# A change to a kernel

A Trainium2 kernel in raw Bass. Each change is traced through the code before it is run; then its result is given, and at the end why.

## The inputs

From the reference program:

~~~python
kernel_name = 'mk_xattn_seq_d2_seqx_r4_08a0d3'
~~~

The reference program's inputs, by name, type and shape:

~~~text
x: float32 [16, 512, 256]
ctx_768: float32 [16, 64, 192]
L0_xattn_Wqkv: float32 [256, 768]
L0_xattn_Wproj_sa: float32 [256, 256]
L0_xattn_bproj_sa: float32 [256]
L0_xattn_g1: float32 [256]
L0_xattn_b1: float32 [256]
L0_xattn_Wq_ca: float32 [256, 256]
L0_xattn_Wkv_ca: float32 [192, 512]
L0_xattn_Wproj_ca: float32 [256, 256]
L0_xattn_bproj_ca: float32 [256]
L0_xattn_g2: float32 [256]
L0_xattn_b2: float32 [256]
L0_xattn_Wff1: float32 [256, 1024]
L0_xattn_bff1: float32 [1024]
L0_xattn_Wff2: float32 [1024, 256]
L0_xattn_bff2: float32 [256]
L0_xattn_g3: float32 [256]
L0_xattn_b3: float32 [256]
L1_xattn_W_proj: float32 [192, 256]
L1_xattn_b_proj: float32 [256]
L1_xattn_g_state: float32 [256]
L1_xattn_beta_state: float32 [256]
L1_xattn_g_input: float32 [256]
L1_xattn_beta_input: float32 [256]
L1_xattn_g_out: float32 [256]
L1_xattn_beta_out: float32 [256]
L1_xattn_W_u: float32 [512, 256]
L1_xattn_b_u: float32 [256]
L1_xattn_W_r: float32 [512, 256]
L1_xattn_b_r: float32 [256]
L1_xattn_W_n: float32 [512, 256]
L1_xattn_b_n: float32 [256]
~~~

## The kernel

This version passes the check below. Parts that the changes do not touch are left out, as marked.

~~~python
import concourse.bass as bass
from concourse import mybir
from contextlib import ExitStack
def build(nc, x, ctx_768, l0_wqkv, l0_wproj_sa, l0_bproj_sa, l0_g1, l0_b1, l0_wq_ca, l0_wkv_ca, l0_wproj_ca,
          l0_bproj_ca, l0_g2, l0_b2, l0_wff1, l0_bff1, l0_wff2, l0_bff2, l0_g3, l0_b3, l1_w_proj, l1_b_proj,
          l1_g_state, l1_beta_state, l1_g_input, l1_beta_input, l1_g_out, l1_beta_out, l1_w_u, l1_b_u, l1_w_r,
          l1_b_r, l1_w_n, l1_b_n, out):
    f32 = mybir.dt.float32
    f32r = mybir.dt.float32r
    bf16 = mybir.dt.bfloat16
    ALU = mybir.AluOpType
    ACT = mybir.ActivationFunctionType
    AX = mybir.AxisListType
    B, T, D = x.shape
    C, DC = ctx_768.shape[1:]
    DFF = l0_wff1.shape[1]
    P = 128
    H = 16
    DH = D // H
    NT = T // P
    NF = D // P
    NFF = DFF // P
    NC = 2
    CK = [P, DC - P]
    HG = 4
    NG = H // HG
    NP = H // 2
    QW = 32
    EPS = 1e-5
    ATT_SCALE = float(DH) ** -0.5
    ROUTE_SCALE = float(D) ** -0.5
    MASKED = -1e30
    SA_K = 3 * DH
    SA_KM = SA_K + 2
    CA_K = 6 * DH
    CA_KM = CA_K + 4
    es = ExitStack()
    with es:
        def sb(name, shape, dt=f32):
            return es.enter_context(nc.sbuf_tensor(name, shape, dt))
        def sb_over(name, shape, dt, name2, shape2, dt2):
            with nc.sbuf_tensor(name, shape, dt) as first:
# ... lines 43 to 45 left out
        wproj_sa = sb("wproj_sa", [P, NG // 2, D])
        wproj_ca = sb("wproj_ca", [P, NG // 2, D])
# ... lines 48 to 51 left out
        wff2_hi = sb("wff2_hi", [P, NFF, D], f32r)
        wff2_lo = sb("wff2_lo", [P, NFF, D], f32r)
        wtok = sb("wtok", [P, NC, D])
        w_u = sb("w_u", [P, 2 * NF, D])
        w_r = sb("w_r", [P, 2 * NF, D])
        w_n = sb("w_n", [P, 2 * NF, D])
        COLS = ["g1", "b1", "g2", "b2", "g3", "b3", "g_state", "beta_state", "g_input", "beta_input",
                "btok", "b_u", "b_r", "b_n"]
        cols_dram = [l0_g1, l0_b1, l0_g2, l0_b2, l0_g3, l0_b3, l1_g_state, l1_beta_state, l1_g_input,
                     l1_beta_input, l1_b_proj, l1_b_u, l1_b_r, l1_b_n]
        cols = sb("cols", [P, len(COLS), NF])
        bff1 = sb("bff1", [P, NFF])
        half_bias = sb("half_bias", [P, 2, NF])
        bproj_sa_row = sb("bproj_sa_row", [P, D])
        bproj_ca_row = sb("bproj_ca_row", [P, D])
        bff2_row = sb("bff2_row", [P, D])
        btok_row = sb("btok_row", [P, D])
        gout_row = sb("gout_row", [P, D])
        bout_row = sb("bout_row", [P, D])
        def col(name, f):
            return cols[:, COLS.index(name), f:f + 1]
# ... lines 73 to 79 stand in the diff
        NORMS = ("ln1", "ln2", "ln3", "psn", "inn", "fin")
        stats_of = sb("stats", [P, len(NORMS), NT, 6])
        mv_of = sb("mv", [P, len(NORMS), NT, 2])
        ve_of = sb("ve", [P, len(NORMS), NT])
        rstd_of = sb("rstd", [P, len(NORMS), NT])
        xh = sb("xh", [P, NT, D])
        x_ln = xh
        hT_a = sb("hT_a", [P, NF, T])
        hidden_sb = hT_a
        psnT = hT_a
        hT = sb("hT", [P, NF, T])
        h3_parts, weighed_sb = sb_over("h3_parts", [P, 2, NF, T], f32r, "weighed_sb", [P, 2, 2, T], f32)
        h3_hi, h3_lo = h3_parts[:, 0], h3_parts[:, 1]
        parts = sb("parts", [P, 2, NF, T], f32r)
        part_hi, part_lo = parts[:, 0, :, :], parts[:, 1, :, :]
        att2T = part_hi.bitcast(f32)
        q_st = sb("q_st", [P, NP, T], f32r)
        k_st = sb("k_st", [P, NP, T], f32r)
        q2_st = sb("q2_st", [P, NP, T], f32r)
        gT_lo = q2_st
        v_sa = sb("v_sa", [P, NT, H, QW])
        negm = sb("negm", [P, NT, H])
        negm2 = sb("negm2", [P, NT, H])
        nm2 = sb("nm2", [P, NT, 2, H], f32r)
        nmT = sb("nmT", [2 * H, T], f32r)
        gT_hi, probs = sb_over("gT_hi", [P, NFF, T], f32r, "probs", [P, 2, HG, T], f32)
        ff_f32 = probs[:, :, :, :].rearrange("p w f t -> p w (f t)")
        turned, packed = weighed_sb[:, 0], weighed_sb[:, 1]
        inv = sb("inv", [P, T // QW])
        attT = sb("attT", [P, NG // 2, T])
        ctx_sb = sb("ctx_sb", [P, DC])
        ctxT = sb("ctxT", [P, NC, P])
        k2_hi = sb("k2_hi", [P, NF, C], f32r)
        k2_lo = sb("k2_lo", [P, NF, C], f32r)
        k2_st = sb("k2_st", [P, NP, 2 * C], f32r)
        v_ca = sb("v_ca", [P, NP, 2 * QW])
        tokT = sb("tokT", [P, NF, C])
        tok = sb("tok", [P, D])
        rmax = sb("rmax", [P, 2 * NT])
        rden = sb("rden", [P, 2 * NT])
        route = turned[:, 0, 0:NT * C].rearrange("p (t c) -> p t c", c=C)
        routeT = turned[:, 0, NT * C:NT * C + 2 * P].rearrange("p (i c) -> p i c", c=P)
        gates = sb("gates", [P, 4, NF, T])
# ... lines 123 to 126 left out
        d_q = nc.dram_tensor("d_q", [2, D, T], f32, kind="Internal").ap()
        d_k = nc.dram_tensor("d_k", [2, D, T], f32, kind="Internal").ap()
        d_q2 = nc.dram_tensor("d_q2", [2, D, T], f32, kind="Internal").ap()
        d_k2 = nc.dram_tensor("d_k2", [2, D, C], f32, kind="Internal").ap()
        bank = [es.enter_context(nc.psum_tensor(f"bank{k}", [P, 512], f32)) for k in range(3)]
        acc = [es.enter_context(nc.psum_tensor("acc0", [P, 512], f32))]
        wide = [es.enter_context(nc.psum_tensor(f"wide{k}", [P, 2, 512], f32)) for k in range(2)]
        MAX_UNITS = []
        for qb in range(NT):
            per = T // ((qb + 1) * P)
            MAX_UNITS += [(qb, h, per) for h in range(0, H, 2 * per)]
        ST_UNITS = [(g, kb, pr) for g in range(NG) for kb in range(NT) for pr in range(2)]
# ... lines 139 to 141 left out
        NS = NG * NT
        NMAX = len(MAX_UNITS)
        def attend(lo, hi):
            steps = []
            for st in range(lo, hi):
                steps += [("A", "st", st)] if st < NS else []
                steps += [("A", "pv", st - 1)] if st else []
                if st and st % NT == 0:
                    steps += [("A", "norm", st // NT - 1)]
# ... lines 151 to 164 left out
        at = 0
# ... lines 166 to 172 left out
        for text, more in (("Bpsn_stat BxT", 2), ("Broute", 2), ("Bpsn_norm", 1), ("BpsnT", 1), ("BrouteT", 1),
                           ("Brouted Bra.0 Binn_stat", 1), ("Bra.1 Binn_norm", 1), ("BinnT Aload_x", 1), ("Brb.0", 1),
                           ("Brb.1", 1), ("Bu.0", 1), ("Bu.1", 1)):
# ... lines 176 to 185 left out
        PER, S = {}, {}
        def sem(name, per):
            PER[name] = per
            S[name] = es.enter_context(nc.semaphore(name))
        def n(name, b, c):
            j, off = b
            assert off * PER[name] + c > 0, "a wait for nothing"
            return j * PER[name] + (off * PER[name] + c)
        for ln in NORMS:
            sem(f"{ln}_var", NT + 1)
            sem(f"{ln}_rstd", 1)
            sem(f"{ln}_norm", NT)
        for name, per in [
            ("x_in", 16), ("x_res_in", 16), ("ctx_in", 32),
            ("h1", NF), ("h2", NF), ("h3", NF), ("psn_done", NF), ("inn_done", NF), ("xT_done", NF),
            ("q_hi_done", NF), ("k_hi_done", NF), ("q_lo_done", NF), ("k_lo_done", NF),
            ("q_hi_out", 16 * NF), ("q_lo_out", 16 * NF), ("k_hi_out", 16 * NF), ("k_lo_out", 16 * NF),
            ("q2_hi_out", 16 * NF), ("q2_lo_out", 16 * NF), ("k2_hi_out", 16), ("k2_lo_out", 16),
            ("q_stacked", 16 * 6), ("k_stacked", 16 * 6), ("q2_stacked", 16 * 6), ("k2_stacked", 16 * 12),
            ("v_done", 2), ("ctxT_done", 1), ("k2_hi_done", 1), ("k2_lo_done", 1), ("v2_done", 2),
# ... lines 206 to 212 stand in the diff
            ("exp2_done", NP // 2), ("pv2_turned", NG), ("sum2_inv", NG), ("pv2_divided", NG),
            ("att2_done", NG // 2), ("x2_done", 2),
            ("x_biased", 1), ("x1b_done", 1), ("x2b_done", 1), ("h3_hi_done", NF), ("h3_lo_done", NF),
            ("gelu_done", NFF), ("gelu_hi", NFF), ("gelu_lo", NFF), ("x3_done", NT),
            ("rmax_done", 1), ("rbias_done", 1), ("rexp_done", NT), ("rtotal_done", 1), ("rden_done", 1),
            ("routeT_done", 1), ("routed_done", NT), ("tr_done", NF), ("tu_done", NF), ("rp_done", NF),
            ("cand_done", NF), ("diff_done", NF), ("step_done", NF), ("new_done", NF), ("gained", 1),
            ("y_done", 1),
        ]:
            sem(name, per)
        sem("y_stored", 16)
        sem("y_left", 1)
        BANK_OF = {
            "ln1T": [(("ln1T", f), ("h1", f + 1)) for f in range(NF)],
            "q": [(("q", f), ("q_lo_done", f + 1)) for f in range(NF)],
            "k": [(("k", f), ("k_lo_done", f + 1)) for f in range(NF)],
            "negm": [(("negmT", 0), ("nmT_done", 1))],
            "ctxT": [(("ctxT", 0), ("ctxT_done", 1))],
# ... lines 231 to 244 left out
            "new": [(("new", i), ("fin_norm", 2 * i + 2)) for i in range(2)],
        }
        for g in range(NG):
# ... lines 248 to 259 left out
        ACC_OF = {("pv", NT * g): [(("pv", g), ("pv_turned", g + 1))] for g in range(NG)}
        ACC_OF["ra", 0] = [(("r", 0), ("tr_done", 1))]
        WIDE_OF = {("max", u): [(("max", u), ("max_done", u + 1))] for u in range(len(MAX_UNITS))}
        WIDE_OF.update({("st", st): [(("st", u), ("exp_done", u + 1)) for u in (2 * st, 2 * st + 1)]
                        for st in range(NS)})
        WIDE_OF.update({("max2", t): [(("max2", t), ("max2_done", t + 1))] for t in range(NT)})
        WIDE_OF.update({("st2", u): [(("st2", u), ("exp2_done", u + 1))] for u in range(NP // 2)})
        BY_STEPS = {("pv", g): ("pv_used", NT * (g + 1)) for g in range(NG)}
# ... lines 268 to 270 left out
        for ring, tiles, of in (("bank", bank, BANK_OF), ("acc", acc, ACC_OF), ("wide", wide, WIDE_OF)):
# ... lines 272 to 321 left out
        def outs_batch(now, b, use):
            if use == "q2":
                return now.batch("P"), 0
            if use == "q":
                return (now.batch("B"), 1) if now.phase not in ("fill0", "fill1") else (None, 0)
            return b, 1
        def run(eng, now, steps):
            for phase, (_, order) in PHASES.items():
                now.phase = phase
                if phase == "loop":
                    for now.j in range(B - 3):
                        for stage, name, i in order:
                            if name in steps:
                                steps[name](now.batch(stage), i)
                    now.j = 0
                else:
                    for stage, name, i in order:
                        if name in steps:
                            steps[name](now.batch(stage), i)
        first_in = es.enter_context(nc.semaphore("first_in"))
        w_in = es.enter_context(nc.semaphore("w_in"))
        prepared = es.enter_context(nc.semaphore("prepared"))
# ... lines 344 to 350 stand in the diff
        x_v = x.rearrange("b (t p) d -> b p t d", p=P)
        out_v = out.rearrange("b (t p) d -> b p t d", p=P)
        @block.sync
        def _(sp):
            loads = {first_in: 0, w_in: 0}
            def load(dst, src, arrived=w_in):
                loads[arrived] += 16
                sp.dma_start(dst, src).then_inc(arrived, 16)
            load(wqkv[:, :, :], l0_wqkv.rearrange("(f p) n -> p f n", p=P), first_in)
            sp.dma_start(x_ln[:, :, :], x_v[0]).then_inc(S["x_in"], 16)
            with nc.allow_non_contiguous_dma(reason="vectors over features, once"):
                for i, v in enumerate(cols_dram):
                    load(cols[:, i, :], v.rearrange("(f p) -> p f", p=P), first_in)
                load(bff1[:, :], l0_bff1.rearrange("(f p) -> p f", p=P), first_in)
            assert loads[first_in] == N_FIRST
            def load_rest(b, _):
                if now.phase != "fill0":
                    return
                for row, v in ((bproj_sa_row, l0_bproj_sa), (bproj_ca_row, l0_bproj_ca), (bff2_row, l0_bff2),
# ... lines 370 to 379 left out
                for dst, w in ((wproj_sa, l0_wproj_sa), (wproj_ca, l0_wproj_ca)):
                    wv = w.rearrange("(q e j d) n -> e j d q n", e=2, j=HG, d=DH)
                    for j in range(HG):
                        for e in range(2):
                            row = j * QW + e * DH
                            load(dst[row:row + DH, :, :], wv[e, j])
# ... lines 386 to 400 left out
            def load_x(b, _):
# ... lines 402 to 404 left out
                sp.dma_start(xs[:, :, :], x_v[b[0] + b[1]]).then_inc(S["x_res_in"], 16)
# ... lines 406 to 412 left out
            def stack(b, name, dram, slots, dst, base_odd):
                for p in range(2):
# ... lines 415 to 417 left out
                    src = dram[p].rearrange("(m e d) t -> e d m t", e=2, d=DH)
                    for slot in range(3):
                        if slots[slot] == p:
                            for e in range(2):
                                row = e * base_odd + slot
                                sp.dma_start(dst[row:row + 3 * DH - slot:3, :, :].bitcast(f32), src[e])\
# ... lines 424 to 426 left out
            def stack_a(b, _):
                if now.phase != "fill0":
                    sp.wait_ge(S["exp_done"], n("exp_done", b, 0))
                stack(b, "q", d_q, Q_SLOTS, q_st, P // 2)
                stack(b, "k", d_k, K_SLOTS, k_st, P // 2)
# ... lines 432 to 436 left out
            def stack_k2(b, _):
                for p, part in enumerate(("hi", "lo")):
                    out_sem = f"k2_{part}_out"
                    sp.wait_ge(S[out_sem], n(out_sem, b, 16))
                    src = d_k2[p].rearrange("(m e d) c -> e d m c", e=2, d=DH)
                    for slot, of in enumerate((1, 0, 0)):
                        if of == p:
                            for e in range(2):
                                row = e * 3 * DH + slot
                                for half in range(2):
                                    heads = slice(4 * half, 4 * half + 4)
                                    sp.dma_start(k2_st[row:row + 3 * DH - slot:3, heads, e * C:e * C + C].bitcast(f32),
                                                 src[e][:, heads, :]).then_inc(S["k2_stacked"], 16)
            def maxima(b, ready, done, dst, row_of):
                sp.wait_ge(S[ready], n(ready, b, 1))
                for part in range(4):
                    row = row_of(part)
                    sp.dma_start(dst[row:row + 1, :, :].bitcast(f32), nmT[part * NP:part * NP + NP, :].bitcast(f32))\
                      .then_inc(S[done], 16)
            run(sp, now, {
                "load_p": load_p, "load_ctx": load_ctx, "load_x": load_x, "load_rest": load_rest,
                "q": lambda b, _: parts_out(b, "q", d_q),
                "k": lambda b, _: parts_out(b, "k", d_k),
                "q2": lambda b, _: parts_out(b, "q2", d_q2),
                "stack": stack_a, "k2": k2_out, "k2_stack": stack_k2,
                "stack2": lambda b, _: stack(b, "q2", d_q2, Q_SLOTS, q2_st, 3 * DH),
                "negm": lambda b, _: maxima(b, "nmT_done", "max_stacked", q_st, lambda p: p // 2 * 64 + SA_K + p % 2),
                "negm2": lambda b, _: maxima(b, "nmT2_done", "max2_stacked", q2_st, lambda p: CA_K + p),
# ... lines 465 to 471 stand in the diff
            pool.affine_select(out=ident[:, :], in_=ident[:, :], compare_op=ALU.not_equal, fill=1.0, base=0,
                               pattern=[[-1, P]], channel_multiplier=1).then_inc(consts, 1)
            pool.affine_select(out=ident_bf[:, :], in_=ident_bf[:, :], compare_op=ALU.not_equal, fill=1.0, base=0,
# ... lines 475 to 482 stand in the diff
                k = NORMS.index(ln)
                def step(b, _):
                    pool.wait_ge(S[f"{ln}_var"], n(f"{ln}_var", b, NT + 1))
                    pool.tensor_tensor(rstd_of[:, k, :], ve_of[:, k, :], neg_half[:, :], ALU.pow)\
                        .then_inc(S[f"{ln}_rstd"], 1)
                return step
            def bias(tile, row, ready, count, done):
                def step(b, _):
                    pool.wait_ge(S[ready], n(ready, b, count))
                    for t in range(NT):
                        last = pool.tensor_tensor(tile[:, t, :], tile[:, t, :], row[:, :], ALU.add)
                    last.then_inc(S[done], 1)
                return step
            def finish(b, _):
                pool.wait_ge(S["fin_norm"], n("fin_norm", b, NT))
                for t in range(NT):
                    last = pool.tensor_tensor(y_sb[:, t, :], y_sb[:, t, :], gout_row[:, :], ALU.mult)
                last.then_inc(S["gained"], 1)
                pool.wait_ge(S["gained"], n("gained", b, 1))
                for t in range(NT):
                    last = pool.tensor_tensor(y_sb[:, t, :], y_sb[:, t, :], bout_row[:, :], ALU.add)
                last.then_inc(S["y_done"], 1)
                pool.wait_ge(S["y_done"], n("y_done", b, 1))
# ... lines 506 to 515 stand in the diff
            act.wait_ge(first_in, N_FIRST)
            act.wait_ge(consts_dve, N_CONST_DVE)
            act.wait_ge(consts, N_CONST)
            now = Now()
            def turned(use, dst, done, gain, bias):
                def step(b, _):
                    for f in range(NF):
                        ps = full(act, now, (use, f))
                        act.activation(dst[:, f, :], ps[:, :], ACT.Identity, scale=col(gain, f), bias=col(bias, f))\
                           .then_inc(S[done], 1)
                return step
            def turned_high(b, _):
                for f in range(NF):
                    ps = full(act, now, ("ln3T", f))
                    for dst, done in ((hT, "h3"), (h3_hi, "h3_hi_done")):
                        act.activation(dst[:, f, :], ps[:, :], ACT.Identity, scale=col("g3", f), bias=col("b3", f))\
                           .then_inc(S[done], 1)
            def high(use, before):
                def step(b, _):
                    for f in range(NF):
                        ps = full(act, now, (use, f))
                        ob, own = outs_batch(now, b, use)
                        if ob is not None and f == 0:
                            act.wait_ge(S[f"{before}_lo_done"], n(f"{before}_lo_done", ob, own * NF))
                            act.wait_ge(S[f"{before}_hi_out"], n(f"{before}_hi_out", ob, own * 16 * NF))
                        act.activation(part_hi[:, f, :], ps[:, :], ACT.Copy).then_inc(S[f"{use}_hi_done"], 1)
                return step
            def values(b, i):
                ps = full(act, now, ("v", i))
                for t in range(2):
                    last = act.activation(v_sa[:, 2 * i + t, :, 0:DH],
                                          ps[:, t * D:t * D + D].rearrange("p (h d) -> p h d", h=H), ACT.Copy)
                last.then_inc(S["v_done"], 1)
            def ctx_turned(b, _):
                ps = full(act, now, ("ctxT", 0))
                act.activation(ctxT[:, 0, :], ps[:, 0:P], ACT.Copy)
                act.activation(ctxT[0:CK[1], 1, :], ps[0:CK[1], P:2 * P], ACT.Copy).then_inc(S["ctxT_done"], 1)
            def keys2_high(b, _):
                ps = full(act, now, ("k2", 0))
                act.activation(k2_hi[:, :, :], ps[:, 0:NF * C].rearrange("p (f c) -> p f c", f=NF), ACT.Copy)\
                   .then_inc(S["k2_hi_done"], 1)
            def values2(b, _):
                ps = full(act, now, ("v2", 0))
                for e in range(2):
                    rows = slice(e * C, e * C + C)
                    act.activation(v_ca[rows, :, e * QW:e * QW + DH],
                                   ps[rows, 0:D].rearrange("p (t e d) -> p e t d", e=2, d=DH)[:, e], ACT.Copy)\
                       .then_inc(S["v2_done"], 1)
            def tokens_turned(b, _):
                ps = full(act, now, ("tokT", 0))
                for f in range(NF):
                    act.activation(tokT[:, f, :], ps[:, f * C:f * C + C], ACT.Identity, bias=col("btok", f))\
                       .then_inc(S["tokT_done"], 1)
            def maxima(use, done):
                def step(b, _):
                    ps = full(act, now, (use, 0))
                    act.activation(nmT[:, :], ps[0:2 * H, :], ACT.Copy).then_inc(S[done], 1)
                return step
            def exps(b, st):
                kb = st % NT
                if st == 0 and now.phase == "fill1":
                    act.wait_ge(prepared, N_PREPARED)
                for pr in range(2):
                    ps = full(act, now, ("st", 2 * st + pr))
                    if st >= 2:
                        act.wait_ge(S["pv_used"], n("pv_used", b, st - 1))
                    act.activation(probs[:, st % 2, 2 * pr:2 * pr + 2, kb * P:T], ps[:, :, 0:T - kb * P], ACT.Exp,
                                   scale=ATT_SCALE).then_inc(S["exp_done"], 1)
# ... lines 584 to 589 left out
            def gelu(b, f):
# ... lines 591 to 593 left out
                act.activation(hidden_sb[:, f % 2, :], ps[:, :], ACT.Gelu, bias=bff1[:, f:f + 1])\
                   .then_inc(S["gelu_done"], 1)
                act.activation(gT_hi[:, f, :], ps[:, :], ACT.Gelu, bias=bff1[:, f:f + 1]).then_inc(S["gelu_hi"], 1)
# ... lines 597 to 600 left out
            def route_exps(b, _):
                ps = full(act, now, ("route", 0))
                act.wait_ge(S["rbias_done"], n("rbias_done", b, 1))
                for t in range(NT):
                    act.activation(route[:, t, :], ps[:, t * C:t * C + C], ACT.Exp, bias=rmax[:, NT + t:NT + t + 1],
# ... lines 606 to 610 left out
            def gate(i, use, dst, done):
                def step(b, f):
                    ps = full(act, now, (use, f))
                    act.activation(dst[:, f, :], ps[:, :], ACT.Tanh, scale=0.5, bias=half_bias[:, i, f:f + 1])\
                       .then_inc(S[done], 1)
                return step
            def candidate(b, f):
                ps = full(act, now, ("n", f))
                act.activation(cand[:, f, :], ps[:, :], ACT.Tanh, bias=col("b_n", f)).then_inc(S["cand_done"], 1)
            run(act, now, {
                "ln1T": turned("ln1T", hT_a, "h1", "g1", "b1"),
                "q": high("q", "q2"), "k": high("k", "q"), "q2": high("q2", "k"),
                "v": values, "ctxT": ctx_turned, "k2": keys2_high, "v2": values2, "tokT": tokens_turned,
                "ln2T": turned("ln2T", hT, "h2", "g2", "b2"),
                "ln3T": turned_high,
                "psnT": turned("psnT", psnT, "psn_done", "g_state", "beta_state"),
                "innT": turned("innT", hT, "inn_done", "g_input", "beta_input"),
                "negm": maxima("negmT", "nmT_done"), "negm2": maxima("negm2T", "nmT2_done"),
                "st": exps, "st2": exps2,
                "ff1": gelu, "xT": state_turned, "route": route_exps, "routeT": route_turned,
                "rb": gate(0, "r", t_r, "tr_done"), "u": gate(1, "u", t_u, "tu_done"), "n": candidate,
            })
        @block.vector
        def _(dve):
            dve.memset(k_st[:, :, :].bitcast(f32), 1.0).then_inc(consts_dve, 1)
            dve.memset(k2_st[:, :, :].bitcast(f32), 0.0).then_inc(consts_dve, 1)
            dve.wait_ge(consts_dve, 2)
            dve.memset(k2_st[CA_K:CA_K + 2, :, 0:C].bitcast(f32), 1.0).then_inc(consts_dve, 1)
            dve.memset(k2_st[CA_K:CA_KM, :, C:2 * C].bitcast(f32), 1.0).then_inc(consts_dve, 1)
            dve.wait_ge(consts_dve, 4)
            dve.memset(k2_st[CA_K:CA_K + 2, :, C:2 * C].bitcast(f32), 0.0).then_inc(consts_dve, 1)
            dve.wait_ge(zeroed, N_ZERO)
            dve.memset(v_sa[:, :, :, DH:DH + 1], 1.0).then_inc(consts_dve, 1)
            dve.memset(v_ca[0:C, :, DH:DH + 1], 1.0).then_inc(consts_dve, 1)
            dve.memset(v_ca[C:2 * C, :, QW + DH:QW + DH + 1], 1.0).then_inc(consts_dve, 1)
            dve.wait_ge(first_in, N_FIRST)
            dve.tensor_scalar(half_bias[:, 0, :], cols[:, COLS.index("b_r"), :], 0.5, None, ALU.mult)\
               .then_inc(consts_dve, 1)
            dve.tensor_scalar(half_bias[:, 1, :], cols[:, COLS.index("b_u"), :], 0.5, None, ALU.mult)\
               .then_inc(consts_dve, 1)
            now = Now()
            def new_state(t):
                _, k, _, _ = PLACE[now.phase, ("new", t // 2)]
                return bank[k][:, (t % 2) * D:(t % 2) * D + D]
            def stat(ln, src, ready=None):
                k = NORMS.index(ln)
                stats, mv, ve = stats_of[:, k], mv_of[:, k], ve_of[:, k]
                def step(b, _):
                    if ready is not None:
                        dve.wait_ge(S[ready[0]], n(ready[0], b, ready[1]))
                    for t in range(NT):
                        if ln == "fin" and t % 2 == 0:
                            full(dve, now, ("new", t // 2))
                        dve.bn_stats(stats[:, t, :], src(t))
# ... lines 665 to 699 left out
            def maximum(b, u):
                qb, h, per = MAX_UNITS[u]
                w = (qb + 1) * P
                ps = full(dve, now, ("max", u))
                dve.tensor_reduce(negm[:, qb, h:h + 2 * per].rearrange("p (m e) -> p e m", e=2),
                                  ps[:, :, 0:per * w].rearrange("p a (h w) -> p a h w", w=w), AX.X, ALU.max,
# ... lines 706 to 721 left out
            def normalise(use, turned, packed, att, names):
                blocked, inverted, divided, done = names
                blocks = turned.rearrange("p (t r) -> p t r", r=QW)
                pairs = packed.rearrange("p (t e r) -> p e t r", e=2, r=DH)
                def step(b, g):
# ... lines 727 to 731 left out
                    dve.reciprocal(inv[:, :], blocks[:, :, DH]).then_inc(S[inverted], 1)
# ... lines 733 to 735 left out
                    dve.tensor_tensor(pairs[:, g % 2], blocks[:, :, 0:DH],
                                      inv[:, :].unsqueeze(2).to_broadcast([P, T // QW, DH]), ALU.mult)\
# ... lines 738 to 744 left out
            def residual(use, src, biased, done):
                def step(b, i):
# ... lines 747 to 749 left out
                    dve.tensor_tensor(xs[:, 2 * i:2 * i + 2, :], ps[:, :].rearrange("p (t d) -> p t d", t=2),
                                      src[:, 2 * i:2 * i + 2, :], ALU.add).then_inc(S[done], 1)
                return step
            def hidden_residual(b, t):
                if t == 0:
                    dve.wait_ge(S["x2b_done"], n("x2b_done", b, 1))
                ps = full(dve, now, ("ff2", t))
                dve.tensor_tensor(xs[:, t, :], ps[:, 0:D], xs[:, t, :], ALU.add).then_inc(S["x3_done"], 1)
# ... lines 758 to 811 left out
            run(dve, now, {
                "ln1_stat": stat("ln1", of(x_ln), ("x_in", 16)), "ln1_norm": norm("ln1", of(x_ln), x_ln),
                "ln2_stat": stat("ln2", of(xs), ("x1_done", 2)), "ln2_norm": norm("ln2", of(xs), xh),
                "ln3_stat": stat("ln3", of(xs), ("x2_done", 2)), "ln3_norm": norm("ln3", of(xs), xh),
                "psn_stat": stat("psn", of(xs), ("x3_done", NT)), "psn_norm": norm("psn", of(xs), xh),
                "inn_stat": stat("inn", of(routed), ("routed_done", NT)), "inn_norm": norm("inn", of(routed), xh),
                "fin_stat": stat("fin", new_state), "fin_norm": norm("fin", new_state, y_sb),
                "q": low("q", "q2_lo_out"), "k": low("k", "q_lo_out"), "q2": low("q2", "k_lo_out"),
                "k2": keys2_low, "tok": tokens, "max": maximum, "max2": maximum2,
                "split_max": split_max(negm, "max_done", len(MAX_UNITS), "nm_hi_done", "nm_lo_done"),
                "negm2": split_max(negm2, "max2_done", NT, "nm2_hi_done", "nm2_lo_done"),
                "norm": normalise("pv", turned[:, 0, :], packed[:, 0, :], attT,
                                  ("pv_turned", "sum_inv", "pv_divided", "att_done")),
                "norm2": normalise("pv2", turned[:, 1, :], packed[:, 1, :], att2T,
                                   ("pv2_turned", "sum2_inv", "pv2_divided", "att2_done")),
                "proj": residual("proj", xs, "x_biased", "x1_done"),
                "prepare": prepare, "ln3T": h3_low, "ff1": hidden_low,
                "proj2": residual("proj2", xs, "x1b_done", "x2_done"), "ff2": hidden_residual,
                "route": route_max, "routeT": route_sum, "routed": routed_norm, "rb": reset, "n": update,
            })
        @block.tensor
        def _(pe):
            pe.wait_ge(first_in, N_FIRST)
            pe.wait_ge(consts, N_CONST)
            pe.wait_ge(consts_dve, N_CONST_DVE)
            now = Now()
            def turn(use, src, ready):
                def step(b, _):
                    for f in range(NF):
                        ps = free(pe, now, b, (use, f))
                        for t in range(NT):
                            if f == 0:
                                pe.wait_ge(S[ready], n(ready, b, t + 1))
                            last = pe.transpose(ps[:, t * P:t * P + P], src[:, t, f * P:f * P + P], ident[:, :])
                        last.then_inc(filled(now, (use, f)), 1)
                return step
            def project_T(use, w, at, rhs, ready):
                def step(b, _):
                    for f in range(NF):
                        ps = free(pe, now, b, (use, f))
                        for kt in range(NF):
                            pe.wait_ge(S[ready], n(ready, b, kt + 1))
                            last = pe.matmul(ps[:, :], w[:, kt, at + f * P:at + f * P + P], rhs[:, kt, :],
                                             start=(kt == 0), stop=(kt == NF - 1))
                        last.then_inc(filled(now, (use, f)), 1)
                return step
# ... lines 858 to 864 left out
            def ctx_turn(b, _):
                ps = free(pe, now, b, ("ctxT", 0))
                pe.wait_ge(S["ctx_in"], n("ctx_in", b, 32))
                for c in range(NC):
                    last = pe.transpose(ps[0:CK[c], c * P:c * P + P], ctx_sb[:, c * P:c * P + CK[c]], ident[:, :])
# ... lines 870 to 878 left out
                    last.then_inc(filled(now, (use, 0)), 1)
                return step
            def ctx_rows(use, w, at):
                def step(b, _):
                    ps = free(pe, now, b, (use, 0))
                    for c in range(NC):
                        last = pe.matmul(ps[:, 0:D], ctxT[0:CK[c], c, :], w[0:CK[c], c, at:at + D],
                                         start=(c == 0), stop=(c == NC - 1))
                    last.then_inc(filled(now, (use, 0)), 1)
                return step
            def scores(b, u):
                if u == 0:
                    pe.wait_ge(S["q_stacked"], n("q_stacked", b, PER["q_stacked"]))
                    pe.wait_ge(S["k_stacked"], n("k_stacked", b, PER["k_stacked"]))
                qb, h0, per = MAX_UNITS[u]
                w = (qb + 1) * P
                ps = free(pe, now, b, ("max", u))
                for i in range(2 * per):
# ... lines 897 to 906 stand in the diff
                    pe.wait_ge(S["q2_stacked"], n("q2_stacked", b, PER["q2_stacked"]))
                    pe.wait_ge(S["k2_stacked"], n("k2_stacked", b, PER["k2_stacked"]))
                ps = free(pe, now, b, ("max2", t))
                for m in range(NP):
                    at = (m % 4) * 2 * C
                    last = pe.matmul(ps[:, m // 4, at:at + 2 * C], q2_st[0:CA_K, m, t * P:t * P + P],
                                     k2_st[0:CA_K, m, :], start=True, stop=True)
                last.then_inc(filled(now, ("max2", t)), 1)
            def turn_max(use, ready):
                def step(b, _):
                    ps = free(pe, now, b, (use, 0))
                    pe.wait_ge(S[ready], n(ready, b, 1))
                    for t in range(NT):
                        last = pe.transpose(ps[0:2 * H, t * P:t * P + P],
                                            nm2[:, t, :, :].bitcast(f32).rearrange("p a h -> p (a h)"), ident[:, :])
                    last.then_inc(filled(now, (use, 0)), 1)
                return step
            def scores_T(b, st):
                g, kb = st // NT, st % NT
                if st == 0:
                    pe.wait_ge(S["max_stacked"], n("max_stacked", b, 64))
                for pr in range(2):
                    u = 2 * st + pr
# ... lines 930 to 946 stand in the diff
                last.then_inc(S["pv_used"], 1)
            def scores2_T(b, u):
                if u == 0:
                    pe.wait_ge(S["max2_stacked"], n("max2_stacked", b, 64))
                ps = free(pe, now, b, ("st2", u))
                for i in range(2):
                    last = pe.matmul(ps[:, i, :], k2_st[0:CA_KM, 2 * u + i, :], q2_st[0:CA_KM, 2 * u + i, :],
                                     start=True, stop=True)
                last.then_inc(filled(now, ("st2", u)), 1)
            def weigh2(b, g):
                if g == 0:
                    pe.wait_ge(S["v2_done"], n("v2_done", b, 2))
                ps = free(pe, now, b, ("pv2", g))
                pe.wait_ge(S["exp2_done"], n("exp2_done", b, g + 1))
                for i in range(2):
                    last = pe.matmul(ps[i * 2 * QW:i * 2 * QW + 2 * QW, :], v_ca[:, 2 * g + i, :],
                                     probs2[:, 2 * g + i, :], start=True, stop=True)
                last.then_inc(filled(now, ("pv2", g)), 1)
            def project_out(use, w, src, done):
                def step(b, i):
                    ps = free(pe, now, b, (use, i))
                    for t in (2 * i, 2 * i + 1):
                        for q in range(NG // 2):
                            if t == 0:
                                pe.wait_ge(S[done], n(done, b, q + 1))
                            last = pe.matmul(ps[:, (t % 2) * D:(t % 2) * D + D], src[:, q, t * P:t * P + P],
                                             w[:, q, :], start=(q == 0), stop=(q == NG // 2 - 1))
                    last.then_inc(filled(now, (use, i)), 1)
                return step
            def hidden(b, f):
                ps = free(pe, now, b, ("ff1", f))
                first = True
                for kt in range(NF):
                    cols_f = slice(f * P, f * P + P)
# ... lines 981 to 991 left out
            def hidden_out(b, t):
                ps = free(pe, now, b, ("ff2", t))
                tokens = slice(t * P, t * P + P)
# ... lines 995 to 1004 left out
            def prepare(b, _):
                if now.phase == "fill0":
                    pe.wait_ge(w_in, N_LOAD)
                    pe.wait_ge(prepared, N_PREPARED)
# ... lines 1009 to 1017 left out
            def route_turn(b, _):
                ps = free(pe, now, b, ("routeT", 0))
                pe.wait_ge(S["rexp_done"], n("rexp_done", b, NT))
                for i in range(2):
                    last = pe.transpose(ps[:, i * P:i * P + P],
                                        turned[:, 0, 2 * i * C:2 * i * C + 2 * C], ident[:, :])
                last.then_inc(filled(now, ("routeT", 0)), 1)
            def route_tokens(b, _):
                pe.wait_ge(S["routeT_done"], n("routeT_done", b, 1))
                pe.wait_ge(S["tok_done"], n("tok_done", b, 1))
                for i in range(2):
                    ps = free(pe, now, b, ("routed", i))
                    rows = slice(i * C, i * C + C)
                    for t in (i, i + 2):
                        last = pe.matmul(ps[:, (t // 2) * D:(t // 2) * D + D], routeT[rows, t // 2, :], tok[rows, :],
# ... lines 1033 to 1047 left out
            def new_turn(b, _):
                for i in range(2):
# ... lines 1050 to 1052 left out
                    for t in (2 * i, 2 * i + 1):
                        for f in range(NF):
                            at = (t % 2) * D + f * P
                            last = pe.transpose(ps[:, at:at + P], cand[:, f, t * P:t * P + P], ident[:, :])
                    last.then_inc(filled(now, ("new", i)), 1)
            run(pe, now, {
                "ln1T": turn("ln1T", x_ln, "ln1_norm"), "ln2T": turn("ln2T", xh, "ln2_norm"),
                "ln3T": turn("ln3T", xh, "ln3_norm"), "psnT": turn("psnT", xh, "psn_norm"),
                "innT": turn("innT", xh, "inn_norm"), "xT": turn("xT", xs, "x3_done"),
# ... lines 1062 to 1066 left out
                "negm2": turn_max("negm2T", "nm2_lo_done"), "st": scores_T, "pv": weigh, "st2": scores2_T,
# ... lines 1068 to 1070 left out
                "prepare": prepare, "ff1": hidden, "ff2": hidden_out, "route": route_scores, "routeT": route_turn,
# ... lines 1072 to 1099 left out
~~~

## The check

Each version is built for the chip and then run in the instruction-level simulator with its race detector on. The run must end, and the outputs must be finite and agree with the reference within bounds. A version can fail by a data race, a semaphore race, a deadlock, NaN or inf, wrong values, a read of memory that it has not written, or a refusal by the build. The simulator fills memory that was never written with NaN and refuses most reads of bytes that still belong to an earlier tile.

## Change 1, to the kernel above

~~~diff
--- before.py
+++ after.py
@@ -73,7 +73,6 @@
         ident = sb("ident", [P, P])
         ident_bf = sb("ident_bf", [P, P], bf16)
         mask_bf = sb("mask_bf", [P, P], bf16)
-        maskT_bf = sb("maskT_bf", [P, P], bf16)
         neg_half = sb("neg_half", [P, NT])
         mark = sb("mark", [P, 1])
         xs = sb("xs", [P, NT, D])
@@ -206,7 +205,7 @@
             ("tokT_done", NF), ("tok_done", 1),
             ("max_done", len(MAX_UNITS)), ("nm_hi_done", 1), ("nm_lo_done", 1), ("nmT_done", 1),
             ("max_stacked", 64),
-            ("exp_done", len(ST_UNITS)), ("pv_used", NG * NT),
+            ("exp_done", len(ST_UNITS)), ("hidden", len(ST_UNITS)), ("pv_used", NG * NT),
             ("pv_turned", NG), ("sum_inv", NG), ("pv_divided", NG), ("att_done", NG // 2), ("x1_done", 2),
             ("q2_hi_done", NF), ("q2_lo_done", NF),
             ("max2_done", NT), ("nm2_hi_done", 1), ("nm2_lo_done", 1), ("nmT2_done", 1), ("max2_stacked", 64),
@@ -344,7 +343,7 @@
         zeroed = es.enter_context(nc.semaphore("zeroed"))
         consts = es.enter_context(nc.semaphore("consts"))
         consts_dve = es.enter_context(nc.semaphore("consts_dve"))
-        N_ZERO, N_CONST, N_CONST_DVE, N_PREPARED = 6, 5, 10, 5
+        N_ZERO, N_CONST, N_CONST_DVE, N_PREPARED = 5, 4, 10, 5
         N_FIRST = 16 * (len(COLS) + 2)
         N_LOAD = 16 * (6 + 6 + 2 * NC + 2 * 2 * HG)
         block = es.enter_context(nc.Block())
@@ -465,7 +464,7 @@
             })
         @block.gpsimd
         def _(pool):
-            for tile in (v_sa, ident, ident_bf, mask_bf, maskT_bf, v_ca):
+            for tile in (v_sa, ident, ident_bf, mask_bf, v_ca):
                 pool.memset(tile[:], 0.0).then_inc(zeroed, 1)
             pool.memset(neg_half[:, :], -0.5).then_inc(consts, 1)
             pool.wait_ge(zeroed, N_ZERO)
@@ -475,8 +474,6 @@
                                pattern=[[-1, P]], channel_multiplier=1).then_inc(consts, 1)
             pool.affine_select(out=mask_bf[:, :], in_=mask_bf[:, :], compare_op=ALU.is_ge, fill=MASKED, base=0,
                                pattern=[[-1, P]], channel_multiplier=1).then_inc(consts, 1)
-            pool.affine_select(out=maskT_bf[:, :], in_=maskT_bf[:, :], compare_op=ALU.is_ge, fill=MASKED, base=0,
-                               pattern=[[1, P]], channel_multiplier=-1).then_inc(consts, 1)
             pool.wait_ge(consts, N_CONST)
             now = Now()
             def root(ln):
@@ -506,10 +503,17 @@
                 pool.dma_start(out_v[b[0] + b[1]], y_sb[:, :, :]).then_inc(S["y_stored"], 16)
                 pool.wait_ge(S["y_stored"], n("y_stored", b, 16))
                 pool.tensor_tensor(mark[:, :], neg_half[:, 0:1], neg_half[:, 0:1], ALU.mult).then_inc(S["y_left"], 1)
+            def hide(b, st):
+                kb = st % NT
+                for pr in range(2):
+                    pool.wait_ge(S["exp_done"], n("exp_done", b, 2 * st + pr + 1))
+                    block = probs[:, st % 2, 2 * pr:2 * pr + 2, kb * P:kb * P + P]
+                    pool.affine_select(out=block, in_=block, compare_op=ALU.is_ge, fill=0.0, base=0,
+                                       pattern=[[0, 2], [1, P]], channel_multiplier=-1).then_inc(S["hidden"], 1)
             run(pool, now, {**{f"{ln}_stat": root(ln) for ln in NORMS},
                             "bias_a": bias(xs, bproj_sa_row, "x_res_in", 16, "x_biased"),
                             "ln2_norm": bias(xs, bproj_ca_row, "ln2_norm", NT, "x1b_done"),
-                            "ln3_norm": bias(xs, bff2_row, "ln3_norm", NT, "x2b_done"), "fin_norm": finish})
+                            "ln3_norm": bias(xs, bff2_row, "ln3_norm", NT, "x2b_done"), "fin_norm": finish, "st": hide})
             pool.wait_ge(S["y_stored"], n("y_stored", (0, B), 0))
         @block.scalar
         def _(act):
@@ -897,10 +901,12 @@
                     e, m, at = i % 2, (h0 + i) // 2, (i // 2) * w
                     pe.matmul(ps[:, e, at:at + w], q_st[64 * e:64 * e + SA_K, m, qb * P:qb * P + P],
                               k_st[64 * e:64 * e + SA_K, m, 0:w], start=(i < 2), stop=False)
-                for e in range(2):
-                    diagonal = ps[:, e, 0:per * w].rearrange("p (h w) -> p h w", w=w)[:, :, qb * P:w]
-                    last = pe.matmul(diagonal, ident_bf[:, :], mask_bf[:, :].unsqueeze(1).to_broadcast([P, per, P]),
-                                     start=False, stop=True)
+                for e, r in ((0, 0), (1, 1), (0, 1), (1, 0)):
+                    rows = slice(64 * r, 64 * r + 64)
+                    diagonal = ps[:, e, 0:per * w].rearrange("p (h w) -> p h w", w=w)[:, :, qb * P + 64 * r:w]
+                    last = pe.matmul(diagonal, ident_bf[rows, :],
+                                     mask_bf[rows, 64 * r:P].unsqueeze(1).to_broadcast([64, per, P - 64 * r]),
+                                     start=False, stop=(e != r))
                 last.then_inc(filled(now, ("max", u)), 1)
             def scores2(b, t):
                 if t == 0:
@@ -930,17 +936,15 @@
                     ps = free(pe, now, b, ("st", u))
                     m = (HG * g + 2 * pr) // 2
                     for i in range(2):
-                        pe.matmul(ps[:, i, 0:T - kb * P], k_st[64 * i:64 * i + SA_KM, m, kb * P:kb * P + P],
-                                  q_st[64 * i:64 * i + SA_KM, m, kb * P:T], start=True, stop=False)
-                    for i in range(2):
-                        last = pe.matmul(ps[:, i, 0:P], ident_bf[:, :], maskT_bf[:, :], start=False, stop=True)
+                        last = pe.matmul(ps[:, i, 0:T - kb * P], k_st[64 * i:64 * i + SA_KM, m, kb * P:kb * P + P],
+                                         q_st[64 * i:64 * i + SA_KM, m, kb * P:T], start=True, stop=True)
                     last.then_inc(filled(now, ("st", u)), 1)
             def weigh(b, st):
                 g, kb = st // NT, st % NT
                 if st == 0:
                     pe.wait_ge(S["v_done"], n("v_done", b, 2))
                 ps = free(pe, now, b, ("pv", g)) if kb == 0 else acc[0]
-                pe.wait_ge(S["exp_done"], n("exp_done", b, 2 * st + 2))
+                pe.wait_ge(S["hidden"], n("hidden", b, 2 * st + 2))
                 for j in range(HG):
                     last = pe.matmul(ps[j * QW:j * QW + QW, kb * P:T], v_sa[:, kb, HG * g + j, :],
                                      probs[:, st % 2, j, kb * P:T], start=(kb == 0), stop=(kb == NT - 1))
~~~

### Trace

1. The hunks, in order.
 - `maskT_bf` is dropped from SBUF.
 - A semaphore `hidden` is added with period `len(ST_UNITS)`.
 - `N_ZERO` goes 6→5 and `N_CONST` 5→4.
 - The memset tuple loses `maskT_bf`, and one `affine_select` goes.
 - A GpSimd step `hide` edits `probs` in place under the key `"st"`.
 - `scores` replaces two full-height mask matmuls per unit by four half-height ones into `wide`, both banks.
 - `scores_T` loses its mask matmuls and closes each group in one matmul.
 - `weigh` waits on `hidden` instead of `exp_done`.

2. Constants. The memset tuple is now v_sa, ident, ident_bf, mask_bf, v_ca: five increments of `zeroed`, so N_ZERO=5 holds. `consts` gets one from `neg_half` and three from the selects on ident, ident_bf and mask_bf: four, matching N_CONST. DVE's `dve.wait_ge(zeroed, N_ZERO)` still covers v_sa and v_ca. No printed line still names `maskT_bf`; the left-out lines cannot be checked for it.

3. Geometry of `hide`. T=4·P is implied by NT=4 (`neg_half` is [P, NT], and `route_turn` uses pairs of tiles). In `probs[:, st % 2, 2*pr:2*pr+2, kb*P:kb*P+P]` the partition is the key inside block kb and the last index is the query inside the same block. The value tested is `0*a + 1*q - 1*p >= 0`, so q>=p is kept and the rest becomes 0.0. That is the predicate of the removed maskT select. The pattern counts 2 and 128 match the block shape [P, 2, P]. Source and destination are fp32 SBUF, which GpSimd may touch; each core works its own partitions and nothing crosses. Later query blocks need no mask, and earlier ones are not computed.

4. Can an unmasked exponent spoil values? The row's subtracted maximum still comes from causal keys, so a hidden score may exceed it and give exp above 1. Overflow needs an excess of about 88 after the 0.25 scale; layer-normalised inputs make that remote. The select replaces the value rather than multiplying, so even a large one vanishes. The denominator comes from the ones column of `v_sa` in `weigh`, after `hide`, so it sees zeros too.

5. Semaphore counts. ST_UNITS has 4·4·2=32 entries. ACT increments `exp_done` once per pr; Pool waits `2*st+pr+1`: st=0 waits 1, 2; st=7 waits 15, 16; st=15 waits 31, 32. Pool then increments `hidden` to the same numbers. PE waits `2*st+2`: 2, 16, 32, with 32 per batch on each side. `hidden` has one incrementing engine, and each increment rides the select itself. The counts agree.

6. Is there a race on `probs`? ACT writes slot st%2; Pool edits after exp_done; PE reads after hidden, which implies both selects and, through Pool's waits, both exponentials. ACT rewrites the slot at st+2 after `pv_used` reaches st+1, meaning pv(st) finished, hence hide(st). The pr=0 select can run while ACT writes pr=1, but those are different head columns. At st=0 and 1 ACT's older orderings on the gT_hi overlay still precede exp_done, so Pool inherits them. The lines of `exps2` are left out; any write there ordered after the last pv is also after hide.

7. Can Pool's queue block in a cycle? Every engine walks the same PHASES list. `hide` at item st needs ACT's exps of that same item, which needs PE's scores_T of it; `attend` places pv(st-1) after st. Pool's other steps (`root`, `bias`, `finish`) wait on items at or before their own place, or on a DMA it issued itself. A store inside `finish` delays a later hide but cannot wait on one. The dependency always points backwards, so no cycle appears in the printed steps.

8. Semantics of the four mask matmuls. `mask_bf[q,k]` is 0 where q>=k and -1e30 otherwise. With r=0, `ident_bf[0:64]` sends rows 0..63 of the mask, all 128 columns, to queries 0..63 and adds zero to the others. With r=1, rows 64..127 and columns 64..127 go to queries 64..127, whose keys 0..63 are all allowed. The union equals the full mask. Shapes: per=4, qb=0: r=0 moves [64,4,128], 512 columns; r=1 moves [64,4,64], output `[:, :, 64:128]`. Middle, qb=1, per=2, w=256: output columns 128:256 or 192:256 of each head. Last, qb=3, per=1, w=512: 384:512 or 448:512. Both operands start at partition 0 or 64, so they are legal.

9. Flags. All four have start=False, following QK matmuls with start on i=0 (bank 0) and i=1 (bank 1), which clear and cover. `stop=(e != r)` closes bank 0 at (0,1) and bank 1 at (1,0), each that bank's last matmul. Columns outside the last closing write were left with stop False before the change too when qb>0, and the Trainium skill's PSUM page says last_mm has no observable effect. The increment rides (1,0), issued last; that page has matmuls complete in program order.

10. Bank conflicts between row tiles. The QK matmuls keep row tile e in bank e, so they never share. The masks go (0,0): tile 0 bank 0; (1,1): tile 1 bank 1; (0,1): tile 1 bank 0; (1,0): tile 0 bank 1. Neighbours never share a bank. Question: can (0,1) overlap (0,0)? (0,0) streams per·128 columns, (1,1) only per·64, so row tile 1 could be free about halfway through (0,0), and (0,1) would write bank 0 beside it. The Trainium skill's PSUM page warns that different row tiles may not write one bank at once, with no stall. Its TensorE page says matmul starts and ends are monotone in program order, but that does not forbid this overlap. No semaphore separates the two; on silicon this stays open. Whether the check sees it depends on whether same-queue PE writes count as ordered, which the printed lines do not settle. The third and fourth do not share a bank, and (1,0) follows (0,1), which follows (1,1) on one row tile, so bank 1 is safe.

11. `scores_T`: each i writes its own bank with start and stop True, K=SA_KM=50 rows from 64·i; all columns 0:T-kb·P are written before ACT reads that range. `last` is i=1, after i=0. The freeing of `wide` by exp_done is unaffected, because Pool never touches PSUM.

12. Weighing. Counts, mask arithmetic, the `probs` handshake and Pool order all close. The riskiest new access is (0,1) into bank 0 beside (0,0), closed only by PE queue order and by the interleave `((0, 0), (1, 1), (0, 1), (1, 0))`; if it is flagged, it is a bank conflict, a data race. The riskiest new SBUF access, Pool's edit, is closed by `pe.wait_ge(S["hidden"], n("hidden", b, 2 * st + 2))`. The forecast is a pass, with the row-tile conflict as the remaining doubt.

Verdict before the run: it passes the check (chance of passing: 69 in 100).

### Result

The version failed with a data race.

~~~text
PsumBankConflict: PSUM bank conflict (core 0): PE WRITE(wide0) and the earlier PE WRITE(wide0) both use PSUM bank 4, partitions 0-31, and nothing orders them: the earlier instruction is PE instruction #33 and engine PE is only synchronized with PE instructions through #16. PSUM collision: two Tensor Engine matmuls from different row tiles (stationary operands at SBUF partitions 0 and 64, tiling mode 64x128) write the same PSUM bank quadrant (partitions 0-127 and 0-127) without ordering. The PE array runs different row tiles of one tiling mode concurrently; on trn2 this is NRT error 1004 (PSUM_COLLISION) at 4 or more fp32 columns per matmul and silently wrong sums at 1-2 columns.
Prior Instruction I-11840 :  PE Matmult out=[dt.float32@wide0_set:[[1024, 128], [1, 512]]] in=[dt.bfloat16@mask_bf_set:[[128, 64], [0, 4], [1, 128]], dt.bfloat16@ident_bf_set:[[128, 64], [1, 128]]] start_tensor_calc=False stop_tensor_calc=False tile_size=(64, 128) tile_position=(0, 0) 
Current Instruction I-11842 :  PE Matmult out=[dt.float32@wide0_set+64:[[1024, 128], [128, 4], [1, 64]]] in=[dt.bfloat16@mask_bf_set+8256:[[128, 64], [0, 4], [1, 64]], dt.bfloat16@ident_bf_set+8192:[[128, 64], [1, 128]]] start_tensor_calc=False stop_tensor_calc=True tile_size=(64, 128) tile_position=(64, 0) 
~~~

## Trying a fix

Step 10 found this: PE instruction #33, I-11840, is (0, 0) at row tile 0, and I-11842 is (0, 1) at row tile 64. Both write bank 4, all partitions, with PE synchronized only through #16. A repair can wait for the first pair's completion before (0, 1); that also orders (1, 0).

~~~diff
--- before.py
+++ after.py
@@ -205,4 +205,5 @@
             ("tokT_done", NF), ("tok_done", 1),
             ("max_done", len(MAX_UNITS)), ("nm_hi_done", 1), ("nm_lo_done", 1), ("nmT_done", 1),
+            ("half_masked", len(MAX_UNITS)),
             ("max_stacked", 64),
             ("exp_done", len(ST_UNITS)), ("hidden", len(ST_UNITS)), ("pv_used", NG * NT),
@@ -903,4 +904,7 @@
                               k_st[64 * e:64 * e + SA_K, m, 0:w], start=(i < 2), stop=False)
                 for e, r in ((0, 0), (1, 1), (0, 1), (1, 0)):
+                    if (e, r) == (0, 1):
+                        last.then_inc(S["half_masked"], 1)
+                        pe.wait_ge(S["half_masked"], n("half_masked", b, u + 1))
                     rows = slice(64 * r, 64 * r + 64)
                     diagonal = ps[:, e, 0:per * w].rearrange("p (h w) -> p h w", w=w)[:, :, qb * P + 64 * r:w]
~~~

The increment rides (1, 1), and matmuls complete in program order, so the wait covers (0, 0), (1, 1) and the QK matmuls before row tiles swap banks. One increment per unit matches the period `len(MAX_UNITS)` and the count `u + 1`. PE waits only on its own earlier matmul, so no cycle arises. One more semaphore is taken. The remaining doubt is a fault in Pool's `hide` that the first one concealed. Chance of passing: 85 in 100.

The patched version passed the check.

The run confirms that the wait on `half_masked` removes the reported conflict and builds without deadlock; the patched version was not run on a chip. The patch cures the fault: the first write of each cross pair, and the QK writes before them, now complete before the swapped writes start. It costs one semaphore and one PE wait in each unit. The printed code shows no other place to mend.

## Why change 1 failed

The rule is in the message and on the Trainium skill's PSUM page: TensorE writes from different row tiles of one tiling mode into one bank and quadrant collide, and software must order them. In the first kernel the mask matmul took all 128 rows of `ident_bf[:, :]`, so it was not one of two 64-row tiles.

A chip can be harmed too: at 4 or more columns per matmul the page gives error 1004, and each of these mask matmuls writes at least 64.

The trace in hindsight. Step 10 named the very pair and the overlap, then left it undecided: "on silicon this stays open" and "Whether the check sees it depends on whether same-queue PE writes count as ordered". The PSUM page it had cited reports the collision as measured and leaves the ordering to software; `rows` by `r` with the bank by `e` was enough to decide. Step 12's "closed only by PE queue order and by the interleave" closes nothing, since queue order is not enough across row tiles.

Step 10 also calls bank 1 safe. `(1, 1)` and `(1, 0)` are likewise different row tiles in one bank with no wait between them, so by the message's rule they are likely a second conflict (not run alone). The QK writes of bank 0 against `(0, 1)`, and of bank 1 against `(1, 0)`, cross row tiles too (not run alone). The one wait in the patched version orders all of these pairs.

To carry over. When matmuls run on different row tiles, such as 64-row halves, write down the row tile and PSUM bank of every one. Two row tiles of one tiling mode writing one bank and quadrant need an explicit order, and neither PE queue order nor an interleaved matmul to another bank supplies it.
